# A change to a kernel

A Trainium2 kernel in raw Bass. Each change is traced through the code before it is run; then its result is given, and at the end why.

## The inputs

From the reference program:

~~~python
kernel_name = 'mk_perceiver_d2_seqx_r4_be4b20'
~~~

The reference program's inputs, by name, type and shape:

~~~text
x: float32 [1, 256, 512]
ctx_512: float32 [1, 4096, 128]
L0_xattn_Wq: float32 [512, 512]
L0_xattn_Wkv_expand: float32 [1024, 128]
L0_xattn_Wout: float32 [512, 512]
L0_attn_Wq: float32 [512, 512]
L0_attn_bq: float32 [512]
L0_attn_Wk: float32 [128, 512]
L0_attn_bk: float32 [128]
L0_attn_Wv: float32 [128, 512]
L0_attn_bv: float32 [128]
L0_attn_Wo: float32 [512, 512]
L0_attn_bo: float32 [512]
L0_attn_qn_w: float32 [32]
L0_attn_kn_w: float32 [32]
L0_attn_scale: float32 []
L0_ffn_router_w: float32 [32, 512]
L0_ffn_w_gate: float32 [32, 512, 192]
L0_ffn_w_up: float32 [32, 512, 192]
L0_ffn_w_down: float32 [32, 192, 512]
L1_xattn_Wq: float32 [2048, 512]
L1_xattn_w_kc_q: float32 [16, 128, 384]
L1_xattn_w_kc_kv: float32 [16, 128, 128]
L1_xattn_W_qr: float32 [16, 384, 64]
L1_xattn_W_kr: float32 [16, 128, 64]
L1_xattn_Wo: float32 [512, 2048]
L1_attn_W_in: float32 [512, 2320]
L1_attn_conv_w: float32 [4, 1280]
L1_attn_conv_b: float32 [1280]
L1_attn_dt_bias: float32 [16]
L1_attn_A_log: float32 [16]
L1_attn_D: float32 [16]
L1_attn_norm_scale: float32 [1024]
L1_attn_W_out: float32 [1024, 512]
L1_ffn_w_gate_up: float32 [2816, 512]
L1_ffn_w_down: float32 [512, 1408]
~~~

## The kernel

This version passes the check below. Parts that the changes do not touch are left out, as marked.

~~~python
from contextlib import ExitStack
import concourse.bass as bass
from concourse import mybir
P = 128
D = 512
KT = D // P
T = 256
NT = T // P
CD = 128
L = 4096
NH, HD = 16, 32
KVH = 4
# ... lines 13 to 20 left out
XH, XK, XQ, XR = 16, 128, 384, 64
# ... lines 22 to 24 left out
NCH = L // CH
# ... lines 26 to 38 left out
XP = XH // 2
SLOTS = 2 * NCH
# ... lines 41 to 52 left out
        self.engine, self.sem, self.n, self.base = engine, sem, 0, 0
# ... lines 54 to 59 left out
        self.sem, self.before, n = sem, {}, 0
# ... lines 61 to 65 left out
def perceiver(nc, a, out):
    ctx = ExitStack()
    with ctx:
# ... lines 69 to 72 left out
        PS = ctx.enter_context(nc.psum_tensor("PS", [P, 8, 512], F32))
# ... lines 74 to 140 left out
        qr = A("qr", [P, XP, T])
# ... lines 142 to 144 left out
        both = arena
# ... lines 146 to 152 left out
        pH, pL = (A(n, [P, 2, 4, T], F32R) for n in ("pH", "pL"))
# ... lines 154 to 176 left out
        after = A("after", [P, P]); upto = A("upto", [P, T]); gm = A("gm", [P, 3 * P])
# ... lines 178 to 219 left out
        t_done = sem("t_done"); pH_ready = sem("pH_ready"); pL_ready = sem("pL_ready"); v_done = sem("v_done")
        cT_ready = sem("cT_ready"); vX_ps = sem("vX_ps"); vX_ready = sem("vX_ready"); oX_ps = sem("oX_ps"); oX_added = sem("oX_added")
# ... lines 222 to 242 left out
        def wait(eng, s, value):
            if not (isinstance(value, int) and value <= 0):
                eng.wait_ge(s, value)
# ... lines 246 to 261 left out
        def _(sp):
# ... lines 263 to 282 left out
            def gate_up_weights(n, b):
                wait(sp, wL_ready, 2 * n - 2)
                sp.dma_start(rawG[:, b], a["wg"][n]).then_inc(raw_in[b], 16)
                sp.dma_start(rawU[:, b], a["wu"][n]).then_inc(raw_in[b], 16)
            def down_weights(n, b):
                wait(sp, d_ready, n - 1)
# ... lines 289 to 298 left out
            def token_weights(n, i, b):
                wait(sp, hw_ready, n - 1)
# ... lines 301 to 333 left out
            for n in range(XH):
# ... lines 335 to 340 left out
                if n % 2 and n >= 5 and (n - 1) // 2 < XP:
# ... lines 342 to 346 left out
            sp.wait_ge(qr_ready, XP)
# ... lines 348 to 364 left out
            for p in range(XP):
                sp.wait_ge(wint_ready, 2 * p + 1)
                if p + 1 < XP:
                    load_rows(2 * p + 1)
                store_rows(2 * p)
                if p + 2 < XP:
                    sp.wait_ge(wkrL_ready, p + 1)
                    sp.dma_start(wkr[:, p % 2], a["wkr"][p + 2]).then_inc(wkr_in, 16)
                if p + 1 == XP:
                    sp.wait_ge(sX_ps, XP * SLOTS)
# ... lines 375 to 378 left out
                if p + 1 < XP:
# ... lines 380 to 402 left out
        def _(pool):
# ... lines 404 to 435 left out
            for t in range(NT):
                for heads, w in ((slice(0, NH), 0), (slice(NH, NQK), 1)):
                    n = heads.stop - heads.start
                    even, odd = (wn[:, w, :].rearrange("p (i two) -> p i two", two=2)[:, :, e].unsqueeze(1).broadcast_to([P, n, HALF]) for e in range(2))
                    c, sn = (f[:, t, :].unsqueeze(1).broadcast_to([P, n, HALF]) for f in (cosB, sinB))
                    pool.tensor_tensor(tab[:, t, 0, heads, :, 0], even, c, ALU.mult)
                    pool.tensor_tensor(tab[:, t, 0, heads, :, 1], odd, sn, ALU.mult)
                    pool.tensor_tensor(tab[:, t, 1, heads, :, 0], even, sn, ALU.mult)
                    pool.tensor_tensor(tab[:, t, 1, heads, :, 1], odd, c, ALU.mult).then_inc(tabs_ready, 1)
# ... lines 445 to 465 left out
            def split_down(n, i, b):
                pool.wait_ge(dH_ready, n + 1)
                pool.tensor_tensor(dL[:, b].rearrange("p m n -> p (m n)"), rawD[:, b], dH[:, b].rearrange("p m n -> p (m n)").bitcast(F32),
                                   ALU.subtract).then_inc(d_ready, 1)
            def pool_pair(n, i, b):
                pool.wait_ge(hu_ready, n + 1)
                pool.wait_ge(wb_in[b], (i + 1) * 64)
                wait(pool, hL_ready, n)
# ... lines 474 to 481 left out
            pool.tensor_tensor(kvL[:], kvr[:], kvH[:].bitcast(F32), ALU.subtract).then_inc(kvL_ready, 1)
            def low_parts(p):
                pool.wait_ge(wkrH_ready, p + 1)
                pool.tensor_tensor(wkrL[:, p % 2], wkr[:, p % 2], wkrH[:, p % 2].bitcast(F32), ALU.subtract).then_inc(wkrL_ready, 1)
                pool.wait_ge(qsH_ready, p + 1)
                pool.tensor_tensor(qsL[:, p % 2], qr[:, p], qsH[:, p % 2].bitcast(F32), ALU.subtract).then_inc(qsL_ready, 1)
            def round_rows(n):
                pool.wait_ge(winv_ready, n + 1)
                if n < JOBS1:
# ... lines 491 to 493 left out
                    wait(pool, wint_stored, STORED[n])
                    pool.tensor_tensor(wint1[:], wrow1[:], row_rounding, ALU.subtract).then_inc(wint_ready, 1)
                else:
                    step(pool.tensor_scalar(wrow2[:], wrow2[:], winv[:, 0:1], ROUND, ALU.mult, ALU.add))
                    wait(pool, wint_stored, STORED[n])
                    pool.tensor_tensor(wint2[:], wrow2[:], rounding[:, 0:1].broadcast_to([P, FF]), ALU.subtract).then_inc(wint_ready, 1)
# ... lines 500 to 502 left out
            pool.wait_ge(qr_ready, XP)
            for n in range(JOBS):
                round_rows(n)
                if n % 2 == 0 and n // 2 + 2 < XP:
# ... lines 507 to 521 left out
            def pool_ssm(n, i, b):
                wait(pool, d_ps, n - 1)
# ... lines 524 to 539 left out
        def _(act):
# ... lines 541 to 571 left out
            def split_gate_up(n, i, b):
                act.wait_ge(raw_in[b], (i + 1) * 32)
                wait(act, gu_done, n - 1)
# ... lines 575 to 582 left out
            def squares(t):
                act.wait_ge(qkv_ready, t + 1)
                wait(act, msq, t)
# ... lines 586 to 607 left out
            def split_down(n, i, b):
                act.wait_ge(rawD_in[b], (i + 1) * 16)
                wait(act, down_done, n - 1)
                act.activation(dH[:, b].rearrange("p m n -> p (m n)"), rawD[:, b], ACT.Copy).then_inc(dH_ready, 1)
            def act_pair(n, i, b):
# ... lines 613 to 619 left out
                wait(act, hu_ready, n)
                act.activation(sg[:], PS[:, 3 * b:3 * b + 3, 0:T], ACT.Silu).then_inc(sg_ready, 1)
                act.wait_ge(hw_ready, n + 1)
                wait(act, down_done, n - 1)
# ... lines 624 to 639 left out
            def high_parts(p):
                act.wait_ge(wkr_in, 16 * max(p, 1))
                wait(act, key_ps, (p - 2) * NCH + NCH)
                act.activation(wkrH[:, p % 2], wkr[:, p % 2], ACT.Copy).then_inc(wkrH_ready, 1)
            def high_query(p):
                wait(act, qr_ready, p + 1)
                wait(act, sX_ps, (p - 2) * SLOTS + SLOTS)
                act.activation(qsH[:, p % 2], qr[:, p], ACT.Copy).then_inc(qsH_ready, 1)
            def high_keys(p, c):
                act.wait_ge(key_ps, p * NCH + c + 1)
                wait(act, sX_ps, (p - 1) * SLOTS + 2 * c + 2)
# ... lines 651 to 657 left out
            for n in range(XH):
                act.wait_ge(p1_done, n + 1)
                wait(act, p2_done, n - 1)
# ... lines 661 to 667 left out
            ranks_out(XP - 2)
            high_keys(0, NCH - 1)
            ranks_out(XP - 1)
# ... lines 671 to 673 left out
            def first_exps(p):
                wait(act, csum_done, p - 1)
# ... lines 676 to 679 left out
            def contexts_out(p):
                act.wait_ge(v_done, SLOTS * p + SLOTS)
# ... lines 682 to 687 left out
            for p in range(XP):
                for j in range(SLOTS):
                    act.wait_ge(t_done, SLOTS * p + j + 1)
                    wait(act, v_done, SLOTS * p + j - 1)
                    act.activation(pH[:, j % 2], PS[:, 2 + 2 * (j % 2):4 + 2 * (j % 2), :].rearrange("p k (h t) -> p (k h) t", t=T),
                                   ACT.Copy).then_inc(pH_ready, 1)
# ... lines 694 to 697 left out
                    if j % 2 and j + 1 < SLOTS and p + 1 < XP:
                        high_keys(p + 1, (j + 1) // 2)
                    if j == SLOTS - 2 and p + 2 < XP:
                        high_keys(p + 2, 0)
                    if j == 6 and p + 2 < XP:
                        high_parts(p + 2)
                        high_query(p + 2)
                    if j + 2 < SLOTS:
                        for q in range(NT):
                            exps(p, j % 2, q, j // 2 + 1)
                if p + 1 < XP:
                    first_exps(p + 1)
            contexts_out(XP - 1)
            values_out(XP - 1)
# ... lines 712 to 734 left out
            def act_ssm(n, i, b):
                act.wait_ge(d_ps, n + 1)
                wait(act, mh_ready, n - 1)
# ... lines 738 to 772 left out
        def _(dve):
# ... lines 774 to 778 left out
            def ln_apply(k, t):
                dve.wait_ge(ln_rstd, NT * k + t + 1)
                dve.tensor_scalar(xn[:, t, :], x[:, t, :], ln_mv[:, t, 0:1], ln_rs[:, t:t + 1], ALU.subtract, ALU.mult).then_inc(xn_ready, 1)
# ... lines 782 to 839 left out
            def split_gate_up(n, b):
                for j, (raw, hi, lo) in enumerate(((rawG, gH, gL), (rawU, uH, uL))):
                    dve.wait_ge(wH_ready, n * 2 + (j + 1))
                    dve.tensor_tensor(lo[b][:].rearrange("p k m n -> p (k m n)"), raw[:, b],
                                      hi[b][:].rearrange("p k m n -> p (k m n)").bitcast(F32), ALU.subtract).then_inc(wL_ready, 1)
            split_gate_up(0, 0)
            dve.wait_ge(tabs_ready, 2 * NT)
            for t in range(NT):
                dve.wait_ge(qkv_ready, t + 1)
                src = qkv[:, t, 0:NQK * HD].rearrange("p (h d) -> p h d", d=HD)
                dve.tensor_tensor(ab[:, 0], src, tabs[:, t, 0], ALU.mult).then_inc(dve_step, 1)
                step.n += 1
                dve.wait_ge(sq_ready, t + 1)
                step(dve.tensor_reduce(ms[:, t, :], sq[:], AX.X, ALU.add))
                dve.tensor_scalar(ms[:, t], ms[:, t], 1.0 / HD, RMS_EPS, ALU.mult, ALU.add).then_inc(msq, 1)
                step(dve.tensor_tensor(ab[:, 1], src, tabs[:, t, 1], ALU.mult))
                out2, ab2, bb2 = (f.rearrange("p h (i two) -> p h i two", two=2) for f in (qk[:, t], ab[:, 0], ab[:, 1]))
                dve.tensor_tensor(out2[:, :, :, 0], ab2[:, :, :, 0], ab2[:, :, :, 1], ALU.subtract).then_inc(dve_step, 1)
                dve.tensor_tensor(out2[:, :, :, 1], bb2[:, :, :, 0], bb2[:, :, :, 1], ALU.add).then_inc(dve_step, 1)
                step.n += 2
                dve.wait_ge(rms_ready, t + 1)
                step(dve.reciprocal(rms[:, t, :], rms[:, t, :]))
                dve.tensor_tensor(qk[:, t], qk[:, t], rms[:, t, :].unsqueeze(2).broadcast_to([P, NQK, HD]), ALU.mult).then_inc(qk_ready, 1)
            attention(1)
            for q in range(NT):
                residual(1, q)
                if q == NT - 1:
                    dve.sem_inc(x_done, 1)
                ln_stats(q)
            for t in range(NT):
                ln_apply(2, t)
            for t in range(NT):
                dve.wait_ge(xH_ready, t + 1)
                half = slice(t * P, (t + 1) * P)
                dve.tensor_tensor(xL[:, :, half], xnT[:, :, half], xH[:, :, half].bitcast(F32), ALU.subtract).then_inc(xL_ready, 1)
            def dve_pair(n, i, b):
                if not (isinstance(n, int) and n == PAIRS - 1):
                    split_gate_up(n + 1, 1 - b)
                dve.wait_ge(sg_ready, n + 1)
                wait(dve, hw_ready, n)
                dve.tensor_tensor(hu[:], sg[:], PS[:, 3 * b:3 * b + 3, T:2 * T], ALU.mult).then_inc(hu_ready, 1)
                dve.wait_ge(hH_ready, n + 1)
                dve.tensor_tensor(hL[:, b], hw[:], hH[:, b].bitcast(F32), ALU.subtract).then_inc(hL_ready, 1)
            dve.wait_ge(router_pe.sem, router_pe.at("logit_ps", 1))
            logits = PS[:, 6, 0:NT * NE].rearrange("p (t e) -> p t e", e=NE)
            dve.tensor_reduce(lmx[:], logits, AX.X, ALU.max, negate=True).then_inc(router_dve.sem, 1)
            dve.wait_ge(router_act.sem, router_act.at("ex_ready", 1))
            for t in range(NT):
                step(dve.max(top[:, t], ex[:, t]))
                step(dve.match_replace(rest[:, t], top[:, t], ex[:, t], 0.0))
            step(dve.tensor_tensor(rest[:], ex[:], rest[:], ALU.subtract))
            step(dve.tensor_reduce(wsum[:], rest[:], AX.X, ALU.add))
            step(dve.reciprocal(wsum[:], wsum[:]))
            step(dve.tensor_tensor(wt[:], rest[:], wsum[:].unsqueeze(2).broadcast_to([P, NT, NE]), ALU.mult))
            dve.sem_inc(router_dve.sem, 1)
            pairs(dve, dve_pair)
            dve.wait_ge(down_done, PAIRS)
            for t in range(NT):
                step(dve.tensor_tensor(x[:, t, :], x[:, t, :], PS[:, 6 + t, :], ALU.add))
            dve.sem_inc(x_done, 1)
            layer_norm(3)
            for c in range(NCH):
                dve.wait_ge(kvTH_ready, c + 1)
                dve.tensor_tensor(kvTL[:, c * CH:(c + 1) * CH], PS[:, c % 4, :], kvTH[:, c * CH:(c + 1) * CH].bitcast(F32),
                                  ALU.subtract).then_inc(kvTL_ready, 1)
            dve.wait_ge(qtab_in, 32)
            def rotated(n):
                b = n % 2
                dve.wait_ge(p2_done, n + 1)
                wait(dve, qb_ready, n)
                big = PS[:, 2 + 2 * b:4 + 2 * b, :].rearrange("p k (h t) -> p (k h) t", t=T)
                dve.tensor_tensor(qm1[:], big[:, 0:QT], cosQ[:], ALU.mult)
                dve.tensor_tensor(qm2[:, 0], big[:, 1], sinQ[:, 0], ALU.mult)
                dve.tensor_tensor(qm2[:, 1], big[:, 0], sinQ[:, 1], ALU.mult)
                dve.tensor_tensor(qm2[0:LEFT, 2], big[LEFT:P, 2], sinQ[LEFT:P, 2], ALU.mult)
                dve.tensor_tensor(qm2[LEFT:P, 2], big[0:LEFT, 2], sinQ[0:LEFT, 2], ALU.mult).then_inc(qm_ready, 1)
                dve.wait_ge(qm_ready, n + 1)
                wait(dve, p3_done, (n - 4) // 2 + 1)
                dve.tensor_tensor(qb[:, n % 4], qm1[:], qm2[:], ALU.add).then_inc(qb_ready, 1)
            def low_keys(p, c):
                dve.wait_ge(keyH_ready, p * NCH + c + 1)
                at = slice(c * CH, (c + 1) * CH)
                dve.tensor_tensor(keyL[:, at], PS[:, 7, :], keyH[:, at].bitcast(F32), ALU.subtract).then_inc(keyL_ready, 1)
            for n in range(XH):
# ... lines 924 to 933 stand in the diff
                        dve.wait_ge(sX_out, 2 * (p * SLOTS + s) + h + 1)
                        dve.tensor_reduce(nmX[:, p % 2, h, q:q + 1], cmax[:, h, q], AX.X, ALU.max, negate=True).then_inc(nm_ready, 1)
            def add_out(p, h, q, bank):
                k = 4 * p + 2 * h + q
                dve.wait_ge(oX_ps, k + 1)
                dve.wait_ge(recX_ready, p + 1)
                wait(dve, oX_added, k)
                dve.scalar_tensor_tensor(x[:, q, :], PS[:, bank, :], recX[:, p % 2, NT * h + q:NT * h + q + 1], x[:, q, :], ALU.mult, ALU.add).then_inc(oX_added, 1)
            def row_max(n, half):
                if half == 0:
                    dve.wait_ge(wrow_in, 16 * (n + 1))
                if n < JOBS1:
                    ins = dve.tensor_reduce(wmax[:, half:half + 1], wrow1[:, half], AX.X, ALU.max, apply_absolute_value=True)
                else:
                    ins = dve.tensor_reduce(wmax[:, half:half + 1], wrow2[:, half * FF // 2:(half + 1) * FF // 2], AX.X, ALU.max, apply_absolute_value=True)
                if half:
                    step(ins)
                    if n >= JOBS1:
                        step(dve.tensor_tensor(wmax[:, 0:1], wmax[:, 0:1], wmax[:, 1:2], ALU.max))
                    wait(dve, wint_stored, STORED[n])
                    dve.tensor_scalar(wscale[:], wmax[:], 1.0 / QMAX, QEPS, ALU.mult, ALU.max).then_inc(wscale_ready, 1)
                    dve.wait_ge(wscale_ready, n + 1)
                    dve.reciprocal(winv[:], wscale[:]).then_inc(winv_ready, 1)
            for s in range(SLOTS):
                scores_out(0, s)
                if s == 2:
                    low_keys(1, 0)
            for half in range(2):
                row_max(0, half)
# ... lines 963 to 976 stand in the diff
                        row_max(2 * p + 1, j // 2)
                    if p + 1 < XP and j in (12, 14):
                        row_max(2 * p + 2, (j - 12) // 2)
                    if j == SLOTS - 1 and p + 1 < XP:
                        scores_out(p + 1, SLOTS - 1)
                dve.wait_ge(exp_done, 2 * SLOTS * (p + 1))
                dve.tensor_reduce(recX[:, p % 2], csum[:, p % 2], AX.X, ALU.add).then_inc(csum_done, 1)
                dve.wait_ge(csum_done, p + 1)
                dve.reciprocal(recX[:, p % 2], recX[:, p % 2]).then_inc(recX_ready, 1)
            for h in range(2):
                for q in range(NT):
                    add_out(XP - 1, h, q, 2 * h + q)
            dve.wait_ge(oX_added, NT * XH)
            dve.sem_inc(x_done, 1)
            dve.wait_ge(wint_ready, JOBS)
            layer_norm(4)
            def row_scales(scale, inverse, src):
                step(dve.tensor_reduce(scale, src, AX.X, ALU.max, apply_absolute_value=True))
                step(dve.tensor_scalar(scale, scale, 1.0 / QMAX, QEPS, ALU.mult, ALU.max))
                step(dve.reciprocal(inverse, scale))
            def turned_weights(n, b):
                dve.wait_ge(wqT_ps, n + 1)
                dve.tensor_copy(wturned[:, 0:SH * BG * P].rearrange("p (n d) -> p n d", n=SH)[:, n], PSb[:, 4 + b, :]).then_inc(wqT_ready, 1)
            dve.wait_ge(ssm_in, 96)
            dve.wait_ge(ssm_pe.sem, ssm_pe.at("dt", 1))
            step(dve.tensor_tensor(dtv[:], PS[:, 5, 0:NT * SH].rearrange("p (t h) -> p t h", h=SH),
                                   dtb[:].unsqueeze(1).broadcast_to([P, NT, SH]), ALU.add))
            step(dve.scalar_tensor_tensor(dta[:], dtv[:], -1.0, dtv[:], ALU.mult, ALU.max))
            dve.sem_inc(ssm_dve.sem, 1)
            dve.wait_ge(ssm_act.sem, ssm_act.at("dte", 2))
            step(dve.tensor_scalar(dts[:], dte[:], 2.0, None, ALU.add))
            step(dve.reciprocal(dts[:], dts[:]))
            step(dve.tensor_tensor(dts[:], dte[:], dts[:], ALU.mult))
            step(dve.tensor_tensor(dtq[:], dts[:], dts[:], ALU.mult))
            step(dve.tensor_scalar(dtp[:], dtq[:], 1.0 / 15, 1.0 / 13, ALU.mult, ALU.add))
            for k in (11, 9, 7, 5, 3, 1):
                step(dve.tensor_tensor(dtp[:], dtp[:], dtq[:], ALU.mult))
                step(dve.tensor_scalar(dtp[:], dtp[:], 1.0 / k, None, ALU.add))
            step(dve.scalar_tensor_tensor(dtp[:], dts[:], 2.0, dtp[:], ALU.mult, ALU.mult))
            step(dve.scalar_tensor_tensor(dtv[:], dtv[:], 0.0, dtp[:], ALU.max, ALU.add))
            step(dve.scalar_tensor_tensor(av[:], dtv[:], -1.0, alog[:].unsqueeze(1).broadcast_to([P, NT, SH]), ALU.mult, ALU.mult))
            dve.sem_inc(ssm_dve.sem, 1)
            for m in range(0, CT, 2):
                for k in range(1, CONV):
                    for c in (m, m + 1):
                        if k == 1:
                            dve.wait_ge(ssm_act.sem, ssm_act.at("tap", c + 1))
                        ins = dve.scalar_tensor_tensor(cv[:, c], xp[:, c, k:k + T], cw[:, c, k:k + 1], cv[:, c], ALU.mult, ALU.add)
                        if c == m:
                            ins.then_inc(dve_step, 1)
                            step.n += 1
                    step(ins)
                dve.sem_inc(ssm_dve.sem, 2)
            dve.wait_ge(ssm_pe.sem, ssm_pe.at("g", 1))
            dve.wait_ge(ssm_consts, 2)
            step(dve.tensor_tensor(gm[:, 0:T], PS[:, 1, 0:T], upto[:], ALU.mult))
            step(dve.tensor_tensor(gm[:, T:], PS[:, 1, T:T + P], upto[:, 0:P], ALU.mult))
            for t in range(NT):
                dve.wait_ge(ssm_act.sem, ssm_act.at("xs", t + 1))
                dve.tensor_tensor(xdt[:, t].rearrange("p (h c) -> p h c", c=HP), xs[:, t].rearrange("p (h c) -> p h c", c=HP),
                                  dtv[:, t].unsqueeze(2).broadcast_to([P, SH, HP]), ALU.mult).then_inc(ssm_dve.sem, 1)
            def dve_ssm(n, i, b):
                dve.wait_ge(decay_ready, n + 1)
                wait(dve, y_ps, n - 1)
                dve.tensor_tensor(mh[:, b], decay[:, b], gm[:], ALU.mult).then_inc(mh_ready, 1)
                if not (isinstance(n, int) and n < 3):
                    turned_weights(n - 3, 1 - b)
            pairs(dve, dve_ssm, 2)
            dve.wait_ge(skip_ready, NT)
            dve.wait_ge(zs_ready, NT)
            dve.wait_ge(y_ps, SH)
            for t in range(NT):
                step(dve.tensor_tensor(y[:, t], y[:, t], PS[:, 2 * t:2 * t + 2, :].rearrange("p b n -> p (b n)"), ALU.add))
                dve.tensor_tensor(y[:, t], y[:, t], zs[:, t], ALU.mult).then_inc(late_dve.sem, 1)
            dve.wait_ge(late_act.sem, late_act.at("ss", 1))
            step(dve.tensor_scalar(ss[:], ss[:], 1.0 / DI, LN_EPS, ALU.mult, ALU.add))
            dve.sem_inc(late_dve.sem, 1)
            dve.wait_ge(yrs_ready, 1)
            dve.wait_ge(late_pe.sem, late_pe.at("yo", 1))
            for t in range(NT):
# ... lines 1057 to 1088 left out
        def _(pe):
# ... lines 1090 to 1222 left out
            def gate_up(n, i, b):
                pe.wait_ge(wL_ready, n * 2 + 2)
                wait(pe, hu_ready, n - 1)
# ... lines 1226 to 1272 left out
            def p1(n, i, b):
                pe.wait_ge(wqX_in[b], (i + 1) * 16)
                wait(pe, qh_ready, n - 1)
# ... lines 1276 to 1278 left out
            def p2(n, i, b):
                pe.wait_ge(kcq_in[b], (i + 1) * 16)
                pe.wait_ge(qh_ready, n + 1)
                wait(pe, qm_ready, n - 1)
# ... lines 1283 to 1286 left out
            def p3(m):
                pe.wait_ge(wr2_in[m % 2], (m // 2 + 1) * 32)
                pe.wait_ge(qb_ready, 2 * m + 2)
                wait(pe, qr_ready, m)
                for j in range(QT):
                    for h in range(2):
                        mm = pe.matmul(PS[XR * h:XR * h + XR, 6, (m % 2) * T:(m % 2 + 1) * T], wqr[:, 2 * (m % 2) + h, j, :], qb[:, 2 * (m % 2) + h, j, :],
                                       start=(j == 0), stop=(j == QT - 1), skip_group_check=True)
                mm.then_inc(p3_done, 1)
            def keys(p, c):
                if c == 0:
                    pe.wait_ge(wkrL_ready, p + 1)
                for j, (w, v) in enumerate(((wkrH, kvTH), (wkrH, kvTL), (wkrL, kvTH))):
                    mm = pe.matmul(PS[:, 7, :], w[:, p % 2, :], v[:, c * CH:(c + 1) * CH], start=(j == 0), stop=(j == 2))
                mm.then_inc(key_ps, 1)
            pe.wait_ge(kvTL_ready, NCH)
            p1(0, 0, 0)
            for n in range(XH):
                if n + 1 < XH:
                    p1(n + 1, (n + 1) // 2, (n + 1) % 2)
                if n % 2 and n >= 3:
                    p3((n - 3) // 2)
                p2(n, n // 2, n % 2)
                if n % 2:
                    wait(pe, keyL_ready, n // 2)
                    keys(0, n // 2)
            p3(XP - 1)
            def scores(p, s):
                c, q = s // 2, s % 2
                if s == 0:
                    pe.wait_ge(qsL_ready, p + 1)
                if q == 0:
                    pe.wait_ge(keyL_ready, p * NCH + c + 1)
                wait(pe, sX_out, 2 * (p * SLOTS + s))
                for j, (w, v) in enumerate(((qsH, keyH), (qsH, keyL), (qsL, keyH))):
                    for h in range(2):
                        rank = slice(XR * h, XR * h + XR)
                        mm = pe.matmul(PS[:, h, :], w[rank, p % 2, q * P:(q + 1) * P], v[rank, c * CH:(c + 1) * CH], start=(j == 0), stop=(j == 2),
                                       skip_group_check=True)
                mm.then_inc(sX_ps, 1)
            def turn(p, j):
                h, c = j % 2, j // 2
                wait(pe, pL_ready, SLOTS * p + j - 1)
                for q in range(NT):
                    pe.wait_ge(exp_done, 2 * SLOTS * p + (2 * q + h + 1 if c == 0 else 2 * j + q + 1))
                    for m in range(4):
                        at = (m % 2) * T + q * P
                        mm = pe.transpose(PS[:, 2 + 2 * (j % 2) + m // 2, at:at + P], sp_[:, h, q, (4 * c + m) * P:(4 * c + m + 1) * P], ident[:])
                mm.then_inc(t_done, 1)
            def weigh(p, j):
                h, c = j % 2, j // 2
                pe.wait_ge(pL_ready, SLOTS * p + j + 1)
                if c == 0:
                    wait(pe, cT_ready, p)
                for m in range(4):
                    for k, (w, v) in enumerate(((kvH, pH), (kvH, pL), (kvL, pH))):
                        mm = pe.matmul(PS[:, 6, h * T:(h + 1) * T], w[:, 4 * c + m, :], v[:, j % 2, m, :],
                                       start=(j == 0 and m == 0 and k == 0), stop=(c == NCH - 1 and m == 3 and k == 2), skip_group_check=True)
                mm.then_inc(v_done, 1)
            def values(p):
                pe.wait_ge(wo2_in, (p + 1) * 32)
                pe.wait_ge(cT_ready, p + 1)
                for h in range(2):
                    mm = pe.matmul(PS[:, 7, h * T:(h + 1) * T], kcv[:, h, :], cT[:, h, :], start=True, stop=True)
                mm.then_inc(vX_ps, 1)
            def head_out(p, h, q, bank):
                pe.matmul(PS[:, bank, :], vT[:, h, q * P:(q + 1) * P], woX[:, h, :], start=True, stop=True).then_inc(oX_ps, 1)
            for s in range(SLOTS):
                scores(0, s)
                if s == 1:
                    wait(pe, keyL_ready, NCH)
                    keys(1, 0)
            for p in range(XP):
                more = p + 1 < XP
                for j in range(SLOTS):
                    turn(p, j)
                    if j and more:
                        scores(p + 1, j - 1)
                    if p and j == 2:
                        if more:
                            pe.wait_ge(keyL_ready, (p + 1) * NCH + 2)
# ... lines 1368 to 1373 stand in the diff
                    if j % 2 and j + 1 < SLOTS and more:
                        pe.wait_ge(keyL_ready, (p + 1) * NCH + (j + 1) // 2)
                        if p:
                            pe.wait_ge(vX_ready, p - (j < 3))
                            wait(pe, oX_added, 4 * (p - 1) + min(max((j - 3) // 2, 0), 4))
                        keys(p + 1, (j + 1) // 2)
                    if j:
                        weigh(p, j - 1)
                    if j == SLOTS - 2 and p + 2 < XP:
                        pe.wait_ge(keyL_ready, (p + 2) * NCH)
                        keys(p + 2, 0)
                    if j == SLOTS - 1 and more:
                        scores(p + 1, SLOTS - 1)
                weigh(p, SLOTS - 1)
            values(XP - 1)
            pe.wait_ge(vX_ready, XP)
            for h in range(2):
                for q in range(NT):
                    head_out(XP - 1, h, q, 2 * h + q)
            stay_awake(14, 7)
            for t in range(NT):
                turn_tile(4, t, 4)
            pe.wait_ge(xnT_ready, 5 * NT)
            pe.wait_ge(win_in, 32)
            for t in range(NT):
                for kt in range(KT):
                    mm = pe.matmul(PS[:, 5, t * SH:(t + 1) * SH], xnT[:, kt, t * P:(t + 1) * P], win[:, kt, DI + XBC:DIN], start=(kt == 0), stop=(kt == KT - 1))
            mm.then_inc(ssm_pe.sem, 1)
            for m in range(CT):
                for kt in range(KT):
                    mm = pe.matmul(PS[:, m // 2, (m % 2) * T:(m % 2 + 1) * T], win[:, kt, DI + m * P:DI + (m + 1) * P], xnT[:, kt, :],
                                   start=(kt == 0), stop=(kt == KT - 1))
                if m % 2:
                    mm.then_inc(ssm_pe.sem, 1)
            for t in range(NT):
                if t:
                    pe.wait_ge(xp_ready, 2)
                for half in range(2):
                    for kt in range(KT):
                        mm = pe.matmul(PS[:, (6 if t == 0 else 0) + half, :], xnT[:, kt, t * P:(t + 1) * P], win[:, kt, half * 512:(half + 1) * 512],
                                       start=(kt == 0), stop=(kt == KT - 1))
                mm.then_inc(ssm_pe.sem, 1)
            pe.wait_ge(xp_ready, CT // 2)
            pe.wait_ge(ssm_act.sem, ssm_act.at("silu", IT))
            pe.wait_ge(ssm_dve.sem, ssm_dve.at("a", 1))
            for t in range(NT):
                for m in range(IT):
                    mm = pe.transpose(PS[:, 2 + 2 * t + m // 4, (m % 4) * P:(m % 4 + 1) * P], act_[:, m, t * P:(t + 1) * P], ident[:])
                mm.then_inc(ssm_pe.sem, 1)
            pe.wait_ge(zs_ready, NT)
            stay_awake(8, 7)
            pe.wait_ge(ssm_act.sem, ssm_act.at("silu", CT))
            pe.matmul(PS[:, 1, 0:T], act_[:, IT, 0:P], act_[:, IT + 1, :], start=True, stop=True)
            pe.matmul(PS[:, 1, T:T + P], act_[:, IT, P:T], act_[:, IT + 1, P:T], start=True, stop=True).then_inc(ssm_pe.sem, 1)
            pe.wait_ge(ssm_consts, 2)
            Y = PS[:, 0:4, :].rearrange("p (l b) (h c) -> p l (b h) c", l=NT, c=HP)
            xdth = xdt[:].rearrange("p t (h c) -> p t h c", c=HP)
            def log_decay(n, i, b):
                pe.wait_ge(ua_ready, n + 1)
                wait(pe, decay_ready, n - 1)
                pe.matmul(PS[:, 6 + b, 0:T], ua[:, b, 0, :], upto[:], start=True, stop=False)
                pe.matmul(PS[:, 6 + b, P:T], ua[:, b, 2, :], upto[:, 0:P], start=False, stop=True)
                pe.matmul(PS[:, 6 + b, T:T + P], ua[:, b, 1, :], upto[:, 0:P], start=True, stop=True).then_inc(d_ps, 1)
            def ssm_out(n, i, b):
                pe.wait_ge(mh_ready, n + 1)
                pe.matmul(Y[:, 0, n, :], mh[:, b, 0:P], xdth[:, 0, n, :], start=True, stop=True)
                pe.matmul(Y[:, 1, n, :], mh[:, b, P:T], xdth[:, 0, n, :], start=True, stop=False)
                pe.matmul(Y[:, 1, n, :], mh[:, b, T:], xdth[:, 1, n, :], start=False, stop=True).then_inc(y_ps, 1)
            def pe_ssm(n, i, b):
                if not (isinstance(n, int) and n == SH - 1):
                    log_decay(n + 1, i + b, 1 - b)
                ssm_out(n, i, b)
                if isinstance(n, int) and n == 2:
                    pe.wait_ge(wblk_in, 64)
                if not (isinstance(n, int) and n < 2):
                    turn_blocks(n - 2, groups[:, n - 2], b, BG)
            groups = wblk[:, 0:SH * BG].rearrange("p (n e) d -> p n e d", n=SH)
            def turn_blocks(n, src, b, count, ready=None):
                wait(pe, wqT_ready, n - 1 if ready is None else ready)
                for m in range(count):
# ... lines 1454 to 1519 left out
def layouts(i):
# ... lines 1521 to 1541 left out
    return {
# ... lines 1543 to 1550 left out
        "wkr": c(i["L1_xattn_W_kr"].reshape(XP, 2, CD, XR).transpose(0, 2, 1, 3).reshape(XP, CD, 2 * XR)), "kcv": c(i["L1_xattn_w_kc_kv"].transpose(0, 2, 1)),
# ... lines 1552 to 1573 left out
~~~

## The check

Each version is built for the chip and then run in the instruction-level simulator with its race detector on. The run must end, and the outputs must be finite and agree with the reference within bounds. A version can fail by a data race, a semaphore race, a deadlock, NaN or inf, wrong values, a read of memory that it has not written, or a refusal by the build. The simulator fills memory that was never written with NaN and refuses most reads of bytes that still belong to an earlier tile.

## Change 1, to the kernel above

~~~diff
--- before.py
+++ after.py
@@ -924,10 +924,10 @@
                 rotated(n)
                 if n % 2:
                     low_keys(0, n // 2)
-            def scores_out(p, s):
+            def scores_out(p, s, heads=range(2)):
                 c, q = s // 2, s % 2
                 dve.wait_ge(sX_ps, p * SLOTS + s + 1)
-                for h in range(2):
+                for h in heads:
                     dve.tensor_scalar(sp_[:, h, q, c * CH:(c + 1) * CH], PS[:, h, :], 1.0, None, ALU.mult, ALU.max,
                                       accum_out=cmax[:, h, q, c:c + 1]).then_inc(sX_out, 1)
                     if c == NCH - 1:
@@ -963,14 +963,16 @@
             for p in range(XP):
                 for j in range(SLOTS):
                     if j and p + 1 < XP:
-                        scores_out(p + 1, j - 1)
+                        scores_out(p + 1, j - 1, (0,))
+                    dve.wait_ge(pH_ready, SLOTS * p + j + 1)
+                    dve.tensor_tensor(pL[:, j % 2], PS[:, 2 + 2 * (j % 2):4 + 2 * (j % 2), :].rearrange("p k (h t) -> p (k h) t", t=T),
+                                      pH[:, j % 2].bitcast(F32), ALU.subtract).then_inc(pL_ready, 1)
+                    if j and p + 1 < XP:
+                        scores_out(p + 1, j - 1, (1,))
                     if p and j in (4, 6, 8, 10):
                         add_out(p - 1, (j - 4) // 4, (j - 4) // 2 % 2, 7)
                     if j % 2 and j + 1 < SLOTS and p + 1 < XP:
                         low_keys(p + 1, (j + 1) // 2)
-                    dve.wait_ge(pH_ready, SLOTS * p + j + 1)
-                    dve.tensor_tensor(pL[:, j % 2], PS[:, 2 + 2 * (j % 2):4 + 2 * (j % 2), :].rearrange("p k (h t) -> p (k h) t", t=T),
-                                      pH[:, j % 2].bitcast(F32), ALU.subtract).then_inc(pL_ready, 1)
                     if j == SLOTS - 2 and p + 2 < XP:
                         low_keys(p + 2, 0)
                     if p + 1 < XP and j in (0, 2):
@@ -1368,6 +1370,7 @@
                         values(p - 1)
                     if p and j in (4, 6, 8, 10):
                         pe.wait_ge(vX_ready, p)
+                        wait(pe, oX_added, 4 * (p - 1) + (j - 4) // 2)
                         if more:
                             pe.wait_ge(keyL_ready, (p + 1) * NCH + j // 2 + 1)
                         head_out(p - 1, (j - 4) // 4, (j - 4) // 2 % 2, 7)
~~~

### Trace

1. Hunks.
- Hunk 1: `scores_out` gains `heads`; touches `sp_`, `cmax`, `nmX`, PSUM banks 0 and 1, `sX_ps`, `sX_out`, `nm_ready`.
- Hunk 2: on DVE the `pL` subtract moves between the head 0 and head 1 halves of `scores_out(p + 1, j - 1)`, ahead of `add_out` and `low_keys`; touches `pL`, `pH`, banks 2-5 and 7, `pH_ready`, `pL_ready`, `oX_added`, `keyL_ready`.
- Hunk 3: PE waits on `oX_added` before `head_out` into bank 7.

2. Constants. `keys(0, n // 2)` at odd n < 16 gives NCH = 8, so SLOTS = 16, XP = 8; CH = 512, one bank row.

3. Counts in `scores_out`. Each half increments `sX_out` once, head 0 first, so a slot still adds 2. At s = 14, 15 (c = 7), head h waits `2 * (p * SLOTS + s) + h + 1`: for `scores_out(1, 14)`, 61 after the head 0 write, 62 after the head 1 write, matching the running count. `nm_ready` keeps the order h0, h1. The second `sX_ps` wait repeats a value already reached. The undivided calls keep both heads by default.

4. Banks 0 and 1. Can PE overwrite bank 1 before the delayed head 1 read? `wait(pe, sX_out, 2 * (p * SLOTS + s))` for `scores(1, 1)` needs 34, reached only by the head 1 half of slot (1, 0). Closed by that line.

5. Deadlock at the earlier `pH_ready` wait. DVE at (p, j) needs `pH_ready` ≥ 16p+j+1. ACT needs `t_done` 16p+j+1 and `v_done` 16p+j-1. `turn(p, j)` opens PE's trip j and needs `pL_ready` 16p+j-1 (DVE trip j-2); `weigh(p, j-2)` lies in PE trip j-1. All PE waits up to there that name DVE work name trips ≤ j-1. Example p=1, j=5: PE trip 4 waits `keyL_ready` 16+3=19, from `low_keys(2, 2)` in DVE trip 3, and `oX_added` 0. ACT trip j-1 holds `high_keys` (`key_ps` from PE trip j-1) and `exps`, whose waits are left out; at latest they follow DVE work that the old order also placed before this point. The head 1 half and `low_keys` of trip j now come later; their consumers are `scores(p+1, j)` in PE trip j+1, after `turn(p, j+1)`, and waits in PE trip j+1. None precedes `pH_ready` 16p+j+1. ACT lines 694-697 are left out.

6. `exps` against the delayed `nm_ready`. Head 1 of s=14 now follows pL at j=15. `first_exps(p + 1)` runs after ACT's trip 15 copy, which is what pL waits on. No cycle. `exps(p, ...)` inside the loop use pair p's maxima, finished in trip p-1.

7. The `pL` write. Readers: `weigh(p, j-2)` of the same slot j % 2. DVE's `pH_ready` wait follows ACT's `v_done` ≥ 16p+j-1, covering `weigh(p, j-2)`. Its bank read follows ACT's finished copy; `turn(p, j+2)` waits `pL_ready` 16p+j+1. Ordered both ways.

8. Ordering lost by the move. Formerly `pL_ready` of trip j followed `add_out` and `low_keys` of trip j, and PE's `turn`/`weigh` waits on it. Bank 7 users for p=1, more true:
- j=1 `keys(2,1)` waits `keyL_ready` 17; j=2 `values(0)` waits 18 (`low_keys(2,1)`).
- j=3 `keys(2,2)` waits `vX_ready` 1.
- j=4 `head_out` waits `keyL_ready` 19, `oX_added` 0.
- j=5 `keys(2,3)` waits `oX_added` min(1,4)=1, the j=4 `add_out`.
- j=6 `head_out` waits `keyL_ready` 20, `oX_added` 1; j=7 keys waits 2; j=9 waits 3; j=11 waits 4.
- j=14 `keys(3,0)` waits `keyL_ready` 24, from `low_keys(2,7)` at j=13, behind keys at j=13 (`oX_added` 4).
Each write waits explicitly for the last reader; ACT's `high_keys` read precedes `low_keys` through `keyH_ready`.

9. Last pair, p=7, no keys. `head_out` at j=4, 6, 8, 10 writes bank 7 in a row. New waits: 24, 25, 26, 27. `add_out(6,0,0)` has k=24 and raises `oX_added` to 25, so j=6 waits exactly for the previous reader. It runs in DVE trip 4, needing pL(7,4) and `oX_ps` 25 from PE trip 4: no cycle. `values(7)` into bank 7 follows `weigh(7,15)`, which waits `pL_ready` 128, issued on DVE's in-order queue after `add_out` of j=10. `values(6)` at j=2: last bank 7 reader is `low_keys(7,7)` in trip (6,13), before pL(6,15), which `weigh(6,15)` awaited.

10. Other data. `keyL` reads in `scores` wait on `keyL_ready`; `x` updates chain on `oX_added` k; `woX`/`vT` reuse is guarded in left-out lines. `oX_added` has one incrementer, so waits are unambiguous. No new operands or space.

11. Weighing. Counts are unchanged and no cycle appears. The riskiest access is the repeated `head_out` write to bank 7 at p=7, closed by `wait(pe, oX_added, 4 * (p - 1) + (j - 4) // 2)`. Residual risk lies in left-out ACT and SP lines. The version is expected to pass.

Verdict before the run: it passes the check (chance of passing: 85 in 100).

### Result

The version passed the check. It also gave the right result on a Trainium2 chip.

## Why change 1 passed

A near version failed with a data race:

~~~text
PsumBankConflict: PSUM bank conflict (core 0): PE WRITE(PS) and the earlier DVE READ(PS) both use PSUM bank 7, partitions 0-31, and nothing orders them: the earlier instruction is DVE instruction #894 and engine PE is only synchronized with DVE instructions through #893.
[cut]
~~~

From that version to this one:

~~~diff
--- before.py
+++ after.py
@@ -1371,4 +1371,5 @@
                     if p and j in (4, 6, 8, 10):
                         pe.wait_ge(vX_ready, p)
+                        wait(pe, oX_added, 4 * (p - 1) + (j - 4) // 2)
                         if more:
                             pe.wait_ge(keyL_ready, (p + 1) * NCH + j // 2 + 1)
~~~

The change holds because the ordering it removes on PSUM bank 7 is replaced by an explicit wait. In the passing kernel, DVE's `pL` subtract came after `add_out`, so PE's waits on `pL_ready` in `turn` and `weigh` also covered that read of bank 7. After the move, `add_out` follows the increment of `pL_ready`.

For p < 7 the `keys` calls between `head_out` calls wait on `oX_added` themselves. At p = 7 `more` is false and `head_out` writes bank 7 at j = 4, 6, 8, 10 with no `keys` between. The line `wait(pe, oX_added, 4 * (p - 1) + (j - 4) // 2)` asks for 24, 25, 26, 27. `add_out` with k = 24 raises the count to 25, so each write follows the previous read.

The near version lacks that line. At (7, 6) the latest DVE count that PE has waited for is `pL_ready` 117, the subtract of trip 4, and the next DVE instruction is `add_out`. These are likely #893 and #894, with `head_out` as the PE write.

The rule is in the message and in the Trainium skill, "PSUM — Partial Sum Buffer": two engines on one bank and quadrant need a semaphore between them. The near version on a chip: not run.

The trace in hindsight. The forecast was right. Step 9 decided it: at p = 7 the new waits 24, 25, 26, 27 each cover the preceding `add_out`. Step 5 says the consumer is "`scores(p+1, j)` in PE trip j+1"; for j = 15 `scores(p + 1, SLOTS - 1)` runs in trip 15 itself, after `turn(p, 15)` and `weigh(p, 14)`, so no cycle forms. Steps 5, 6 and 10 rested on left-out lines (`exps`, `first_exps`, the reuse of `woX` and `vT`). The pass settles those doubts for the simulator: no deadlock, no race.

To carry over. When an instruction that increments a semaphore moves earlier on its engine, list the reads it used to follow and find an explicit wait for each before the PSUM bank is rewritten. Check the last loop trip separately, where conditional waits such as those under `more` drop out.
